# A change to a kernel

A Trainium2 kernel in raw Bass. Each change is traced through the code before it is run; then its result is given, and at the end why.

## The inputs

From the reference program:

~~~python
kernel_name = 'mk_rec_standalone_d1_rec_r8_b08e5a'
~~~

The reference program's inputs, by name, type and shape:

~~~text
r_dense_inputs: float32 [2048, 13]
r_sparse_inputs: int32 [2048, 26]
L0_rec_tables: float32 [26, 12500, 32]
L0_rec_w_z: float32 [26, 32, 256]
L0_rec_w_p: float32 [26, 26, 256]
L0_rec_l_b: float32 [256]
L0_rec_W1: float32 [269, 128]
L0_rec_b1: float32 [128]
L0_rec_Wf: float32 [128, 1]
L0_rec_bf: float32 [1]
~~~

## The kernel

This version passes the check below. Parts that the changes do not touch are left out, as marked.

~~~python
from contextlib import ExitStack
import concourse.bass as bass
from concourse import mybir
F32 = mybir.dt.float32
I32 = mybir.dt.int32
U32 = mybir.dt.uint32
ALU = mybir.AluOpType
ACT = mybir.ActivationFunctionType
AX = mybir.AxisListType
P = 128
# ... lines 11 to 23 stand in the diff
    ND = dense.shape[1]
    _, VOCAB, E = tables.shape
    NP, H = w_low.shape
    H1 = W1.shape[1]
    TILES = BATCH // P
    PER = P // E
    CH = (NF + PER - 1) // PER
    LAST = NF - PER * (CH - 1)
# ... lines 32 to 38 stand in the diff
    STAGES_BEFORE = [sum(len(stages) for stages in STAGES[:p]) for p in range(PHASES + 1)]
    ALL_STAGES = STAGES_BEFORE[PHASES]
    MOVED = CH - 1
    BLOCKS = 3
    PLACES = 3
    BLOCK = PLACES * Q
    LATE = LAST * E
    EARLY = NP - (P - LATE)
    TAIL = BLOCKS
    PAIR_MOVES = [[(0, 3), (TAIL, TAIL + 1)]] * (GROUPS - 1) + [[(c, c + 1) for c in range(TAIL + 1)]]
# ... lines 49 to 72 stand in the diff
        if p == END and g == NF - 1:
            return POOL_25, g + 1
        return 0, g + 1
    def stage_range(p, s):
        first, end = STAGES[p][s]
        return pairs_before(first) + own_range(p, first)[0], pairs_before(end - 1) + own_range(p, end - 1)[1]
    def stage_pairs(p, s):
        first, end = stage_range(p, s)
        return end - first
    def chunk_fields(j):
        return LAST if j == CH - 1 else PER
    def chunk_rows(j):
        return E * chunk_fields(j)
    def unit_of(p, f):
        return next(u for u, (first, end) in enumerate(UNITS[p]) if first <= f < end)
    def pair_move_of(r, c):
        return next(m for m, (first, end) in enumerate(PAIR_MOVES[r]) if first <= c < end)
    def block_rows(c):
        return min(EARLY - BLOCK * c, BLOCK) if c < TAIL else P
    def stage_of(p, f):
        return next(s for s, (first, end) in enumerate(STAGES[p]) if first <= f < end)
    NPAIRS = pairs_before(NF)
# ... lines 95 to 101 stand in the diff
            return ctx.enter_context(nc.sbuf_tensor(name, shape, dt))
        def ps(name, shape):
            return ctx.enter_context(nc.psum_tensor(name, shape, F32))
        def sem(name):
            return ctx.enter_context(nc.semaphore(name))
        raw = sb("raw", [P, TILES, NF], I32)
        wrap = sb("wrap", [P, TILES, NF])
        bounded = sb("bounded", [P, TILES, NF])
        field_start = sb("field_start", [P, NF], I32)
# ... lines 111 to 121 stand in the diff
        lb_col = sb("lb_col", [P, HALVES])
# ... lines 123 to 132 stand in the diff
        pairs = sb("pairs", [P, K, NP])
        pairs_T = sb("pairs_T", [P, TAIL + 1, K, PLACES, Q])
        pair_rows = sb("pair_rows", [P, TAIL + 1, QUADS, K, Q])
        hidden0 = sb("hidden0", [P, HALVES, BANK])
        hidden1 = sb("hidden1", [H1, BANK])
        scores = sb("scores", [1, BATCH])
        passage = nc.dram_tensor("passage", (MOVED, PER, E, QUADS, K * Q), F32).ap()
        ps_copy = ps("ps_copy", [P, COPIES, PER, K, E])
        ps_h0 = ps("ps_h0", [P, HALVES, BANK])
        ps_h1 = ps("ps_h1", [P, BANK])
        ps_end = ps("ps_end", [P, BANK])
# ... lines 144 to 159 left out
        landed = [[sem(f"landed_{p}_{u}") for u in range(len(UNITS[p]))] for p in range(PHASES)]
        copied = sem("copied")
        multiplied = sem("multiplied")
        summed = sem("summed")
        pool_multiplied = sem("pool_multiplied")
        pool_added = sem("pool_added")
        pool_summed = sem("pool_summed")
        passed = [sem(f"passed_{j}") for j in range(MOVED)]
        rows_in = [sem(f"rows_in_{j}") for j in range(MOVED)]
        rows_turned = sem("rows_turned")
        rows_laid = sem("rows_laid")
        pairs_turned = sem("pairs_turned")
        pairs_laid = sem("pairs_laid")
        tail_turned = sem("tail_turned")
        lz_summed = sem("lz_summed")
        lp_summed = sem("lp_summed")
# ... lines 176 to 183 stand in the diff
        scored = sem("scored")
        stored = sem("stored")
        MLP_LOADS = 6
        def last_field_of(c):
            pairs_end = min(BLOCK * (c + 1), EARLY) if c < TAIL else NP
            return next(g for g in range(NF) if pairs_before(g + 1) >= pairs_end)
        def last_field(r, m):
            return last_field_of(PAIR_MOVES[r][m][1] - 1)
# ... lines 192 to 203 stand in the diff
            return laid[:, :, 0:ABREAST[r], :].rearrange("p q t b -> p q (t b)")
        def across(r, bank):
            if ABREAST[r] == K:
                return bank
            return bank[:, 0:WIDTH[r]].rearrange("p (q x) -> p q x", q=QUADS)
        def products(p, s):
            tiles = tiles_of(p)
            return prod[:, (STAGES_BEFORE[p] + s) % PRODS, 0:tiles * stage_pairs(p, s) * E]\
                .rearrange("p (k n e) -> p k n e", k=tiles, e=E)
        block = ctx.enter_context(nc.Block())
        @block.sync
        def _(sp):
            indices = sparse.rearrange("(p t) f -> p t f", t=TILES)
            sp.dma_start(raw[:, 0:FIRST_TILES, :], indices[:, 0:FIRST_TILES, :]).then_inc(raw_in, DMA)
            sp.dma_start(raw[:, FIRST_TILES:, :], indices[:, FIRST_TILES:, :]).then_inc(rest_in, DMA)
            sp.wait_ge(dense_zeroed, 1)
            sp.dma_start(dense_in[:, :, 0:ND], dense.rearrange("(p t) d -> p t d", t=TILES)).then_inc(dense_loaded, DMA)
            wz_rows = w_z.rearrange("f e h -> (f e) h")
            sp.dma_start(wz[:, :, :], wz_rows[0:MOVED * P, :].rearrange("(j p) h -> p j h", p=P)).then_inc(wz_in, DMA)
            sp.dma_start(w_pair[0:LATE, TAIL, :], wz_rows[MOVED * P:, :]).then_inc(wz_in, DMA)
            for w, w_dram in ((w_pair, w_low), (w_back, w_high)):
                sp.dma_start(w[0:BLOCK, 0:BLOCKS, :], w_dram[0:BLOCK * BLOCKS, :].rearrange("(c p) h -> p c h", p=BLOCK))\
                    .then_inc(w_pair_in, DMA)
                sp.dma_start(w[LATE:P, TAIL, :], w_dram[EARLY:NP, :]).then_inc(w_pair_in, DMA)
            sp.dma_start(w1[:, :, :], W1[0:H, :].rearrange("(c p) n -> p c n", p=P)).then_inc(mlp_in, DMA)
            sp.dma_start(w1_dense[:, :], W1[H:H + ND, :]).then_inc(mlp_in, DMA)
            sp.dma_start(wf[:, :], Wf[:, :]).then_inc(mlp_in, DMA)
            with nc.allow_non_contiguous_dma(reason="bias columns, a few hundred values"):
                sp.dma_start(lb_col[:, :], l_b.rearrange("(c p) -> p c", p=P)).then_inc(mlp_in, DMA)
                sp.dma_start(b1_col[:, :], b1.rearrange("(p o) -> p o", o=1)).then_inc(mlp_in, DMA)
            sp.dma_start(bf_one[:, :], bf.rearrange("(p o) -> p o", o=1)).then_inc(mlp_in, DMA)
            for r in range(ROUNDS):
                n = ABREAST[r]
                for j in range(MOVED):
                    sp.wait_ge(rows_turned, CH * r + j + 1)
                    if r:
                        sp.wait_ge(rows_in[j], DMA * r)
                    for q in range(QUADS):
                        sp.dma_start(passage[j, :, :, q, 0:n * Q].rearrange("u e x -> e u x"),
                                     rows_T[Q * q:Q * (q + 1), j, :, 0:n, :].rearrange("p u k b -> p u (k b)"))\
                            .then_inc(passed[j], DMA)
                    if r:
                        sp.wait_ge(lz_summed, MOVED * (r - 1) + j + 1)
# ... lines 247 to 253 stand in the diff
        def _(pool):
            nc.gpsimd.iota(field_start[:, :], pattern=[[VOCAB, NF]], base=0, channel_multiplier=0)\
                .then_inc(start_made, 1)
            nc.gpsimd.memset(ident[:, :], 0.0).then_inc(ident_zero, 1)
            pool.wait_ge(ident_zero, 1)
# ... lines 259 to 303 stand in the diff
                part = (slice(None), slice(first, end), slice(first_field, end_field))
                nc.vector.tensor_scalar(wrap[part], raw[part], 0.0, float(VOCAB), ALU.is_lt, ALU.mult)\
                    .then_inc(wrap_made, 1)
                dve.wait_ge(wrap_made, n)
                nc.vector.scalar_tensor_tensor(out=bounded[part], in0=raw[part], scalar=float(VOCAB - 1),
                                               in1=wrap[part], op0=ALU.min, op1=ALU.add).then_inc(bounded_made, 1)
                dve.wait_ge(bounded_made, n)
                starts = field_start[:, first_field:end_field].rearrange("p (o f) -> p o f", o=1)\
                    .broadcast_to([P, end - first, end_field - first_field])
                nc.vector.scalar_tensor_tensor(out=which[part], in0=bounded[part], scalar=0.0, in1=starts,
                                               op0=ALU.max, op1=ALU.add).then_inc(which_made, 1)
# ... lines 315 to 324 stand in the diff
                start = stage_range(p, s)[0]
# ... lines 326 to 333 stand in the diff
                                                  rows_of(p)[:, low:high, :, :].rearrange("p f k e -> p k f e"),
                                                  ALU.mult)
                ins.then_inc(multiplied, 1)
# ... lines 337 to 349 stand in the diff
                if r:
                    if j < MOVED:
                        dve.wait_ge(passed[j], DMA * QUADS * r)
                    else:
                        dve.wait_ge(rows_laid, r)
                turned, got = rows_T[:, j, 0:n, 0:k, :], rows[:, r % 2, PER * j:PER * j + n, 0:k, :]
                if k == K:
                    turned, got = turned.rearrange("p f k b -> p (f k b)"), got.rearrange("p f k e -> p (f k e)")
# ... lines 358 to 368 stand in the diff
                    nc.vector.transpose(pairs_T[:, first:end, 0:k, :, :].rearrange("p c k u b -> p k c (u b)"),
                                        pairs[:, 0:k, BLOCK * first:BLOCK * end].rearrange("p k (c x) -> p k c x", x=BLOCK))\
                        .then_inc(pairs_turned, 1)
                else:
                    nc.vector.transpose(pairs_T[:, TAIL, 0:k, 0:LAST, :].rearrange("p k u b -> p k (u b)"),
                                        pairs[:, 0:k, EARLY:NP]).then_inc(pairs_turned, 1)
            def lay_tail(r):
                k = ABREAST[r]
                if r:
                    dve.wait_ge(lp_summed, (TAIL + 1) * r)
                for u in range(LAST):
                    for q in range(QUADS // 2):
# ... lines 381 to 390 stand in the diff
            indices(1, 0, FIRST_TILES, 0, FIRST_FIELDS)
            indices(2, 0, FIRST_TILES, FIRST_FIELDS, NF)
            nc.vector.memset(dense_in[:, :, :], 0.0).then_inc(dense_zeroed, 1)
            dve.wait_ge(rest_in, DMA)
            indices(3, FIRST_TILES, TILES, 0, NF)
            dve.wait_ge(dense_turned, 1)
            for u in range(K):
                ins = nc.vector.tensor_scalar(dense_T[:, :, :, u, :],
                                              ps_end[Q * u:Q * u + ND, :].rearrange("d (r q b) -> d r q b", q=QUADS, b=Q),
                                              0.0, None, ALU.max)
            ins.then_inc(dense_made, 1)
            dve.wait_ge(w_pair_in, 4 * DMA)
            nc.vector.tensor_tensor(w_pair[0:BLOCK, 0:BLOCKS, :], w_pair[0:BLOCK, 0:BLOCKS, :],
# ... lines 404 to 426 stand in the diff
                first, end = UNITS[p][u]
                here = UNITS_BEFORE[p] + u
                n = here + 1 - COPIES
                if n >= 0 and n % 2:
                    before = next(q for q in range(PHASES) if n < UNITS_BEFORE[q + 1])
                    last = UNITS[before][n - UNITS_BEFORE[before]][1] - 1
                    act.wait_ge(multiplied, STAGES_BEFORE[before] + stage_of(before, last) + 1)
                act.wait_ge(landed[p][u], DMA * tiles_of(p) * (end - first))
                nc.scalar.copy(ps_copy[:, copy_of(p, u), 0:end - first, 0:tiles_of(p), :],
                               rows_of(p)[:, first:end, :, :]).then_inc(copied, 1)
            def lay_last_rows(r):
# ... lines 438 to 444 stand in the diff
                ins.then_inc(rows_laid, 1)
            def lay_pairs(r, m, u):
                first, end = PAIR_MOVES[r][m]
                if u == 0:
                    act.wait_ge(pairs_turned, NPM * r + m + 1)
                    if r:
                        act.wait_ge(lp_summed, (TAIL + 1) * (r - 1) + end)
                for q in range(QUADS):
                    ins = nc.scalar.copy(pair_rows[Q * u:Q * (u + 1), first:end, q, 0:ABREAST[r], :],
                                         pairs_T[Q * q:Q * (q + 1), first:end, 0:ABREAST[r], u, :])
                if u == PLACES - 1:
                    ins.then_inc(pairs_laid, 1)
            def lay_last_pairs(r):
                act.wait_ge(pairs_turned, NPM * r + len(PAIR_MOVES[r]))
                for u in range(LAST):
                    for q in range(QUADS // 2, QUADS):
                        ins = nc.scalar.copy(pair_rows[LATE + Q * u:LATE + Q * (u + 1), TAIL, q, 0:ABREAST[r], :],
                                             pairs_T[Q * q:Q * (q + 1), TAIL, 0:ABREAST[r], u, :])
                ins.then_inc(pairs_laid, 1)
            def make_hidden0(r):
                if r == 0:
# ... lines 466 to 473 stand in the diff
                act.wait_ge(h1_summed, r + 1)
                if r:
                    act.wait_ge(logit_made, r)
                nc.scalar.activation(hidden1[:, 0:WIDTH[r]], ps_h1[:, 0:WIDTH[r]], ACT.Relu, bias=b1_col[:, 0:1])\
# ... lines 478 to 540 stand in the diff
            pe.wait_ge(dense_loaded, DMA)
            for g in range(TILES // QUADS):
                ins = nc.tensor.transpose(ps_end[:, g * P:(g + 1) * P],
                                          dense_in[:, QUADS * g:QUADS * (g + 1), :].rearrange("p t d -> p (t d)"),
                                          ident[:, :])
            ins.then_inc(dense_turned, 1)
            pe.wait_ge(dense_made, 1)
            def sum_lz(r, j):
                if r == 0 and j == 0:
                    pe.wait_ge(wz_in, DMA * 2)
                if r and j == 0:
                    pe.wait_ge(hidden0_made, HALVES * r)
                pe.wait_ge(rows_in[j], DMA * (r + 1))
                for h in range(HALVES):
                    ins = nc.tensor.matmul(across(r, ps_h0[:, h, :]), wz[:, j, h * P:(h + 1) * P],
                                           side_by_side(r, field_rows[:, j, :, :, :]), start=(j == 0), stop=False)
                ins.then_inc(lz_summed, 1)
            def sum_lp(r, c):
                if r == 0 and c == 0:
                    pe.wait_ge(w_pair_made, 1)
# ... lines 561 to 582 stand in the diff
            def sum_logit(r):
                pe.wait_ge(hidden1_made, r + 1)
                if r:
# ... lines 586 to 684 stand in the diff
    import numpy as _np
    import concourse.bacc as _bacc
    from concourse import mybir as _mybir
    from concourse.bass_utils import run_bass_kernel_spmd as _run
    w_p = _np.asarray(inputs['L0_rec_w_p'])
    places = [(f, g) for g in range(w_p.shape[0]) for f in range(g + 1)]
# ... lines 691 to 708 left out
~~~

## The check

Each version is built for the chip and then run in the instruction-level simulator with its race detector on. The run must end, and the outputs must be finite and agree with the reference within bounds. A version can fail by a data race, a semaphore race, a deadlock, NaN or inf, wrong values, a read of memory that it has not written, or a refusal by the build. The simulator fills memory that was never written with NaN and refuses most reads of bytes that still belong to an earlier tile.

## Change 1, to the kernel above

~~~diff
--- before.py
+++ after.py
@@ -11,13 +11,13 @@
 Q = 32
 BANK = 512
 DMA = 16
-GROUPS = 4
-PHASES = GROUPS + 2
+WIDE = 3
+ABREAST = [4] * WIDE + [2, 2]
+GROUPS = len(ABREAST)
 PLAIN = [(0, 4), (4, 8), (8, 12)] + [(f, f + 2) for f in range(12, 26, 2)]
 ENDING = [(0, 4), (4, 8), (8, 12)] + [(f, f + 2) for f in range(12, 22, 2)] + [(f, f + 1) for f in range(22, 26)]
-UNITS = [PLAIN] * (PHASES - 1) + [ENDING]
-STAGES = [[(0, 4), (4, 8), (8, 10)] + [(f, f + 2) for f in range(10, 24, 2)] + [(24, 25), (25, 26)]] * (GROUPS - 1)\
-    + [PLAIN] * (PHASES - GROUPS) + [ENDING]
+UNITS = [PLAIN] * (GROUPS - 1) + [ENDING]
+STAGES = [[(0, 4), (4, 8), (8, 10)] + [(f, f + 2) for f in range(10, 24, 2)] + [(24, 25), (25, 26)]] * WIDE + [PLAIN, ENDING]
 PAIRS = 351
 def pnn_kernel(nc, dense, sparse, tables, w_z, w_low, w_high, l_b, W1, b1, Wf, bf, out):
     BATCH, NF = sparse.shape
@@ -32,7 +32,9 @@
     HALVES = H // P
     QUADS = P // Q
     K = BANK // P
-    ROUNDS = TILES // K
+    ROUNDS = GROUPS
+    PHASES = GROUPS
+    FIRST_TILE = [sum(ABREAST[:r]) for r in range(GROUPS)]
     FIRST_TILES = K
     FIRST_FIELDS = 2
     UNITS_BEFORE = [sum(len(units) for units in UNITS[:p]) for p in range(PHASES + 1)]
@@ -49,24 +51,14 @@
     NPM = len(PAIR_MOVES[0])
     COPIES = 4
     END = PHASES - 1
-    TILE_RANGE = [(0, K)] * (ROUNDS - 1) + [(0, 2), (2, K - 1), (K - 1, K)]
-    ABREAST = [K] * (ROUNDS - 1) + [K - 1]
     WIDTH = [n * P for n in ABREAST]
-    TURNS = [[("rows", 0), ("rows", 1), ("rows", 2), ("rows", 3)], [("pairs", 0), ("pairs", 1)], [("rows", 4), ("rows", 5)],
-             [("rows", 6)], [("pairs", 2)], [("pairs", 3)]]
-    SLOTS = [turn for turns in TURNS for turn in turns]
-    POOL_24 = 11
-    POOL_25 = 15
+    POOL_24 = 18
+    POOL_25 = 22
     PRODS = 4
     def pairs_before(g):
         return g * (g + 1) // 2
-    def group_of(p):
-        return min(p, ROUNDS - 1)
-    def group_done_before(p):
-        return {1: 0, 2: 1, 3: 2, END: ROUNDS - 1}.get(p)
     def tiles_of(p):
-        first, end = TILE_RANGE[p]
-        return end - first
+        return ABREAST[p]
     def own_range(p, g):
         if p == END and g == NF - 2:
             return 0, g + 1 - POOL_24
@@ -95,7 +87,7 @@
     MOST = max(tiles_of(p) * stage_pairs(p, s) for p in range(PHASES) for s in range(len(STAGES[p])))
     assert E == Q and PER == QUADS and BATCH % (P * K) == 0 and ND <= Q and H1 == P
     assert NPAIRS == NP == PAIRS and BLOCK * (BLOCKS - 1) < EARLY <= BLOCK * BLOCKS and LATE == 2 * Q
-    assert ROUNDS == GROUPS and all(UNITS[p][-1][1] == STAGES[p][-1][1] == NF for p in range(PHASES))
+    assert sum(ABREAST) == TILES and all(UNITS[p][-1][1] == STAGES[p][-1][1] == NF for p in range(PHASES))
     table_rows = tables.rearrange("f v e -> (f v) e")
     with ExitStack() as ctx:
         def sb(name, shape, dt=F32):
@@ -111,11 +103,10 @@
         which = sb("which", [P, TILES, NF], U32)
         ident = sb("ident", [P, P])
         dense_in = sb("dense_in", [P, TILES, Q])
-        dense_T = sb("dense_T", [ND, ROUNDS, QUADS, K, Q])
+        dense_T = sb("dense_T", [ND, TILES // K, QUADS, K, Q])
         wz = sb("wz", [P, MOVED, H])
         w_pair = sb("w_pair", [P, TAIL + 1, H])
-        solo_T = sb("solo_T", [P, len(SLOTS), P])
-        w_back = solo_T[:, :, :].rearrange("p n b -> p (n b)")[:, 0:(TAIL + 1) * H].rearrange("p (c h) -> p c h", h=H)
+        w_back = sb("w_back", [P, TAIL + 1, H])
         w1 = sb("w1", [P, HALVES, H1])
         w1_dense = sb("w1_dense", [ND, H1])
         wf = sb("wf", [H1, 1])
@@ -123,10 +114,8 @@
         b1_col = sb("b1_col", [H1, 1])
         bf_one = sb("bf_one", [1, 1])
         rows = sb("rows", [P, 2, NF, K, E])
-        spare = rows[:, 0, :, :, :].rearrange("p f k e -> p (f k e)")
-        solo_rows = spare[:, 0:NF * E].rearrange("p (f k e) -> p f k e", k=1, e=E)
-        pool_prod = spare[:, NF * E:(NF + POOL_24 + POOL_25) * E].rearrange("p (n e) -> p n e", e=E)
-        solo_pairs = spare[:, (NF + POOL_24 + POOL_25) * E:(NF + POOL_24 + POOL_25) * E + NP].rearrange("p (k n) -> p k n", k=1)
+        pool_prod = rows[:, (END - 1) % 2, :, :, :].rearrange("p f k e -> p (f k e)")[:, 0:ABREAST[END] * (POOL_24 + POOL_25) * E]\
+            .rearrange("p (n e) -> p n e", e=E)
         rows_T = sb("rows_T", [P, CH, PER, K, Q])
         field_rows = sb("field_rows", [P, MOVED, QUADS, K, Q])
         prod = sb("prod", [P, PRODS, MOST * E])
@@ -176,8 +165,7 @@
         hidden0_made = sem("hidden0_made")
         half_summed = sem("half_summed")
         half_made = sem("half_made")
-        solo_turned = sem("solo_turned")
-        solo_laid = sem("solo_laid")
+        last_rows_moved = sem("last_rows_moved")
         h1_summed = sem("h1_summed")
         hidden1_made = sem("hidden1_made")
         logit_made = sem("logit_made")
@@ -192,12 +180,11 @@
         def ps_copy_bank(c):
             return ps_copy[:, c, :, :, :].rearrange("p f k e -> p (f k e)")
         def rows_of(p):
-            first, end = TILE_RANGE[p]
-            return solo_rows[:, :, :, :] if p == END else rows[:, group_of(p) % 2, :, first:end, :]
+            return rows[:, p % 2, :, 0:ABREAST[p], :]
+        def pair_of_last(n):
+            return pool_prod[:, :, :].rearrange("p (k n) e -> p k n e", k=ABREAST[END])[:, :, n, :]
         def copy_of(p, u):
             return (UNITS_BEFORE[p] + u) % COPIES
-        def turns_of(what, c):
-            return next(n for n, turns in enumerate(TURNS) if (what, c) in turns)
         def side_by_side(r, laid):
             if ABREAST[r] == K:
                 return laid.rearrange("p q t b -> p (q t b)")
@@ -247,7 +234,15 @@
                     sp.wait_ge(passed[j], DMA * QUADS * (r + 1))
                     sp.dma_start(field_rows[:, j, :, 0:n, :].rearrange("p q k b -> p q (k b)"),
                                  passage[j, :, :, :, 0:n * Q].rearrange("u e q x -> (u e) q x")).then_inc(rows_in[j], DMA)
-            sp.wait_ge(scored, ROUNDS + 1)
+            r = END
+            sp.wait_ge(rows_turned, CH * (r + 1))
+            sp.wait_ge(lp_summed, (TAIL + 1) * r)
+            for q in range(QUADS // 2):
+                for u in range(LAST):
+                    sp.dma_start(pair_rows[Q * u:Q * (u + 1), TAIL, q, 0:ABREAST[r], :].rearrange("p k b -> p (k b)"),
+                                 rows_T[Q * q:Q * (q + 1), MOVED, u, 0:ABREAST[r], :].rearrange("p k b -> p (k b)"))\
+                        .then_inc(last_rows_moved, DMA)
+            sp.wait_ge(scored, ROUNDS)
             sp.dma_start(out.rearrange("b o -> o b"), scores[:, :]).then_inc(stored, DMA)
             sp.wait_ge(stored, DMA)
         @block.gpsimd
@@ -259,45 +254,50 @@
             nc.gpsimd.affine_select(out=ident[:, :], in_=ident[:, :], compare_op=ALU.not_equal, fill=1.0, base=0,
                                     pattern=[[-1, P]], channel_multiplier=1).then_inc(ident_made, 1)
             for p in range(PHASES):
-                r = group_of(p)
                 if p == 1:
                     pool.wait_ge(which_made, 3)
-                if 2 <= p < ROUNDS or p == END:
-                    done = ROUNDS - 1 if p == END else p - 1
-                    pool.wait_ge(multiplied, STAGES_BEFORE[done])
-                    pool.wait_ge(rows_turned, CH * done)
+                if p >= 2:
+                    pool.wait_ge(multiplied, STAGES_BEFORE[p - 1])
+                    pool.wait_ge(rows_turned, CH * (p - 1))
                 for f in range(NF):
                     if p == 0 and f == 0:
                         pool.wait_ge(which_made, 1)
                     if p == 0 and f == FIRST_FIELDS:
                         pool.wait_ge(which_made, 2)
                     for k in range(tiles_of(p)):
-                        t = K * r + TILE_RANGE[p][0] + k
+                        t = FIRST_TILE[p] + k
                         nc.gpsimd.indirect_dma_start(
                             rows_of(p)[:, f, k, :], None, table_rows,
                             bass.IndirectOffsetOnAxis(ap=which[:, t, f:f + 1], axis=0),
                         ).then_inc(landed[p][unit_of(p, f)], DMA)
-            pool.wait_ge(landed[END][unit_of(END, NF - 2)], DMA)
-            for u in range(unit_of(END, NF - 1 - POOL_24), unit_of(END, NF - 2)):
-                pool.wait_ge(landed[END][u], DMA * (UNITS[END][u][1] - UNITS[END][u][0]))
-            nc.gpsimd.tensor_tensor(pool_prod[:, 0:POOL_24, :], solo_rows[:, NF - 2, :, :].broadcast_to([P, POOL_24, E]),
-                                    solo_rows[:, NF - 1 - POOL_24:NF - 1, 0, :], ALU.mult)
-            pool.wait_ge(landed[END][unit_of(END, NF - 1)], DMA)
-            for u in range(unit_of(END, POOL_25 - 1) + 1):
-                pool.wait_ge(landed[END][u], DMA * (UNITS[END][u][1] - UNITS[END][u][0]))
-            nc.gpsimd.tensor_tensor(pool_prod[:, POOL_24:, :], solo_rows[:, NF - 1, :, :].broadcast_to([P, POOL_25, E]),
-                                    solo_rows[:, 0:POOL_25, 0, :], ALU.mult).then_inc(pool_multiplied, 1)
+            pool.wait_ge(multiplied, STAGES_BEFORE[END])
+            pool.wait_ge(rows_turned, CH * END)
+            n = ABREAST[END]
+            for u in range(unit_of(END, NF - 1 - POOL_24), unit_of(END, NF - 2) + 1):
+                pool.wait_ge(landed[END][u], DMA * n * (UNITS[END][u][1] - UNITS[END][u][0]))
+            for g, start, first, end in ((NF - 2, 0, NF - 1 - POOL_24, NF - 1), (NF - 1, POOL_24, 0, POOL_25)):
+                if g == NF - 1:
+                    pool.wait_ge(landed[END][unit_of(END, g)], DMA * n)
+                    for u in range(unit_of(END, POOL_25 - 1) + 1):
+                        pool.wait_ge(landed[END][u], DMA * n * (UNITS[END][u][1] - UNITS[END][u][0]))
+                own = rows_of(END)[:, g, :, :].rearrange("p k (o e) -> p k o e", o=1)
+                nc.gpsimd.tensor_tensor(pair_of_last(slice(start, start + end - first)), own.broadcast_to([P, n, end - first, E]),
+                                        rows_of(END)[:, first:end, :, :].rearrange("p f k e -> p k f e"), ALU.mult)\
+                    .then_inc(pool_multiplied, 1)
             for added, wide in enumerate((E // 2, E // 4, E // 8, E // 16)):
                 if added:
                     pool.wait_ge(pool_added, added)
                 else:
-                    pool.wait_ge(pool_multiplied, 1)
+                    pool.wait_ge(pool_multiplied, 2)
                 nc.gpsimd.tensor_tensor(pool_prod[:, :, 0:wide], pool_prod[:, :, 0:wide], pool_prod[:, :, wide:2 * wide],
                                         ALU.add).then_inc(pool_added, 1)
             pool.wait_ge(pool_added, 4)
+            pool.wait_ge(pairs_turned, NPM * END)
+            pool.wait_ge(tail_turned, END)
             first = pairs_before(NF - 1) - POOL_24
-            nc.gpsimd.tensor_tensor(solo_pairs[:, :, first:first + POOL_24 + POOL_25].rearrange("p o n -> p n o"),
-                                    pool_prod[:, :, 0:1], pool_prod[:, :, 1:2], ALU.add).then_inc(pool_summed, 1)
+            summed_pairs = pair_of_last(slice(0, POOL_24 + POOL_25))
+            nc.gpsimd.tensor_tensor(pairs[:, 0:n, first:first + POOL_24 + POOL_25].rearrange("p k (n o) -> p k n o", o=1),
+                                    summed_pairs[:, :, :, 0:1], summed_pairs[:, :, :, 1:2], ALU.add).then_inc(pool_summed, 1)
         @block.vector
         def _(dve):
             def indices(n, first, end, first_field, end_field):
@@ -315,10 +315,7 @@
             def multiply(p, s):
                 n = STAGES_BEFORE[p] + s
                 first, end = STAGES[p][s]
-                if p < END:
-                    dve.wait_ge(copied, UNITS_BEFORE[p] + unit_of(p, end - 1) + 1)
-                else:
-                    dve.wait_ge(landed[END][s], DMA * (end - first))
+                dve.wait_ge(copied, UNITS_BEFORE[p] + unit_of(p, end - 1) + 1)
                 if n >= PRODS - 1 and n % 2:
                     dve.wait_ge(summed, n + 1 - PRODS + 1)
                 tiles = tiles_of(p)
@@ -326,8 +323,8 @@
                 for g in range(first, end):
                     u = unit_of(p, g)
                     low, high = own_range(p, g)
-                    own = solo_rows[:, g, :, :] if p == END else ps_copy[:, copy_of(p, u), g - UNITS[p][u][0], 0:tiles, :]
-                    own = own.rearrange("p k (o e) -> p k o e", o=1)
+                    own = ps_copy[:, copy_of(p, u), g - UNITS[p][u][0], 0:tiles, :]\
+                        .rearrange("p k (o e) -> p k o e", o=1)
                     at = pairs_before(g) + low - start
                     ins = nc.vector.tensor_tensor(products(p, s)[:, :, at:at + high - low, :],
                                                   own.broadcast_to([P, tiles, high - low, E]),
@@ -337,13 +334,11 @@
             def add_up(p, s):
                 n = STAGES_BEFORE[p] + s
                 first, end = stage_range(p, s)
-                low, high = TILE_RANGE[p]
                 dve.wait_ge(multiplied, n + 1)
-                if 0 < p < ROUNDS and s == 0:
+                if p and s == 0:
                     dve.wait_ge(pairs_turned, NPM * p)
                     dve.wait_ge(tail_turned, p)
-                into = solo_pairs[:, :, first:end] if p == END else pairs[:, low:high, first:end]
-                nc.vector.tensor_reduce(into, products(p, s), AX.X, ALU.add).then_inc(summed, 1)
+                nc.vector.tensor_reduce(pairs[:, 0:tiles_of(p), first:end], products(p, s), AX.X, ALU.add).then_inc(summed, 1)
             def turn_rows(r, j):
                 n = chunk_fields(j)
                 k = ABREAST[r]
@@ -358,11 +353,12 @@
                 else:
                     turned, got = turned.rearrange("p f k b -> p f (k b)"), got.rearrange("p f k e -> p f (k e)")
                 nc.vector.transpose(turned, got).then_inc(rows_turned, 1)
-            def turn_pairs(p, m):
-                r = group_of(p)
+            def turn_pairs(r, m):
                 k = ABREAST[r]
                 first, end = PAIR_MOVES[r][m]
-                dve.wait_ge(summed, STAGES_BEFORE[p] + stage_of(p, last_field(r, m)) + 1)
+                dve.wait_ge(summed, STAGES_BEFORE[r] + stage_of(r, last_field(r, m)) + 1)
+                if r == END and first == TAIL:
+                    dve.wait_ge(pool_summed, 1)
                 if r:
                     dve.wait_ge(pairs_laid, NPM * (r - 1) + pair_move_of(r - 1, first) + 1)
                 if first < TAIL:
@@ -381,10 +377,10 @@
                         ins = nc.vector.transpose(pair_rows[LATE + Q * u:LATE + Q * (u + 1), TAIL, q, 0:k, :],
                                                   pairs[Q * q:Q * (q + 1), 0:k, EARLY + Q * u:EARLY + Q * (u + 1)])
                 ins.then_inc(tail_turned, 1)
-            def make_solo_half():
+            def make_hidden0_half(r):
                 dve.wait_ge(half_summed, HALVES)
-                dve.wait_ge(h1_summed, ROUNDS)
-                nc.vector.tensor_scalar(hidden0[:, 1, 0:P], ps_h0[:, 1, 0:P], lb_col[:, 1:2], 0.0, ALU.add, ALU.max)\
+                dve.wait_ge(h1_summed, r)
+                nc.vector.tensor_scalar(hidden0[:, 1, 0:WIDTH[r]], ps_h0[:, 1, 0:WIDTH[r]], lb_col[:, 1:2], 0.0, ALU.add, ALU.max)\
                     .then_inc(half_made, 1)
             dve.wait_ge(raw_in, DMA)
             dve.wait_ge(start_made, 1)
@@ -404,23 +400,20 @@
                                     w_back[0:BLOCK, 0:BLOCKS, :], ALU.add)
             nc.vector.tensor_tensor(w_pair[LATE:P, TAIL, :], w_pair[LATE:P, TAIL, :], w_back[LATE:P, TAIL, :], ALU.add)\
                 .then_inc(w_pair_made, 1)
-            for p in range(PHASES):
-                r = group_of(p)
-                group_ends = p + 1 < PHASES and group_done_before(p + 1) is not None
-                for s in range(len(STAGES[p]) + 1):
-                    if s < len(STAGES[p]):
-                        multiply(p, s)
-                        for j in range(CH if group_ends else 0):
-                            if s == stage_of(p, PER * j + chunk_fields(j) - 1):
+            for r in range(ROUNDS):
+                for s in range(len(STAGES[r]) + 1):
+                    if s < len(STAGES[r]):
+                        multiply(r, s)
+                        for j in range(CH):
+                            if s == stage_of(r, PER * j + chunk_fields(j) - 1):
                                 turn_rows(r, j)
                     if s:
-                        add_up(p, s - 1)
-                        for m in range(len(PAIR_MOVES[r]) if group_ends else 0):
-                            if stage_of(p, last_field(r, m)) == s - 1:
-                                turn_pairs(p, m)
-                if group_ends:
-                    lay_tail(r)
-            make_solo_half()
+                        add_up(r, s - 1)
+                        for m in range(len(PAIR_MOVES[r])):
+                            if stage_of(r, last_field(r, m)) == s - 1:
+                                turn_pairs(r, m)
+                lay_tail(r)
+            make_hidden0_half(END)
         @block.scalar
         def _(act):
             def copy_fields(p, u):
@@ -438,7 +431,7 @@
                 act.wait_ge(rows_turned, CH * (r + 1))
                 if r:
                     act.wait_ge(lp_summed, (TAIL + 1) * r)
-                for q in range(QUADS):
+                for q in range(QUADS // 2 if r == END else 0, QUADS):
                     for u in range(LAST):
                         ins = nc.scalar.copy(pair_rows[Q * u:Q * (u + 1), TAIL, q, 0:ABREAST[r], :],
                                              rows_T[Q * q:Q * (q + 1), MOVED, u, 0:ABREAST[r], :])
@@ -466,8 +459,11 @@
                     act.wait_ge(mlp_in, DMA * MLP_LOADS)
                 else:
                     act.wait_ge(h1_summed, r)
-                act.wait_ge(lp_summed, (TAIL + 1) * (r + 1))
-                for h in range(HALVES):
+                if r < END:
+                    act.wait_ge(lp_summed, (TAIL + 1) * (r + 1))
+                else:
+                    act.wait_ge(half_summed, 1)
+                for h in range(HALVES if r < END else 1):
                     nc.scalar.activation(hidden0[:, h, 0:WIDTH[r]], ps_h0[:, h, 0:WIDTH[r]], ACT.Relu, bias=lb_col[:, h:h + 1])\
                         .then_inc(hidden0_made, 1)
             def make_hidden1(r):
@@ -478,63 +474,37 @@
                     .then_inc(hidden1_made, 1)
             def make_scores(r):
                 act.wait_ge(logit_made, r + 1)
-                places = scores[:, :].rearrange("o (q b t) -> o q t b", q=QUADS, t=TILES)[:, :, K * r:K * r + ABREAST[r], :]
+                places = scores[:, :].rearrange("o (q b t) -> o q t b", q=QUADS, t=TILES)\
+                    [:, :, FIRST_TILE[r]:FIRST_TILE[r] + ABREAST[r], :]
                 nc.scalar.activation(places, ps_end[0:1, 0:WIDTH[r]].rearrange("o (q t b) -> o q t b", q=QUADS, b=Q),
                                      ACT.Sigmoid, bias=bf_one[:, 0:1]).then_inc(scored, 1)
-            def lay_solo(n):
-                what, c = TURNS[n][0]
-                wide = P * len(TURNS[n])
-                act.wait_ge(solo_turned, n + 1)
-                if (what, c) == ("pairs", TAIL):
-                    nc.scalar.copy(solo_T[LATE:P, SLOTS.index(("rows", MOVED)), :], ps_copy_bank(n % COPIES)[0:P - LATE, 0:wide])\
-                        .then_inc(solo_laid, 1)
-                else:
-                    high = chunk_rows(c) if what == "rows" else block_rows(c)
-                    slot = SLOTS.index((what, c))
-                    nc.scalar.copy(solo_T[0:high, slot:slot + len(TURNS[n]), :].rearrange("p n b -> p (n b)"),
-                                   ps_copy_bank(n % COPIES)[0:high, 0:wide]).then_inc(solo_laid, 1)
-            def make_solo_scores():
-                act.wait_ge(half_summed, 1)
-                act.wait_ge(h1_summed, ROUNDS)
-                nc.scalar.activation(hidden0[:, 0, 0:P], ps_h0[:, 0, 0:P], ACT.Relu, bias=lb_col[:, 0:1])\
-                    .then_inc(hidden0_made, 1)
-                act.wait_ge(h1_summed, ROUNDS + 1)
-                act.wait_ge(logit_made, ROUNDS)
-                nc.scalar.activation(hidden1[:, 0:P], ps_h1[:, 0:P], ACT.Relu, bias=b1_col[:, 0:1]).then_inc(hidden1_made, 1)
-                act.wait_ge(logit_made, ROUNDS + 1)
-                nc.scalar.activation(scores[:, :].rearrange("o (p t) -> o p t", t=TILES)[:, :, TILES - 1],
-                                     ps_end[0:1, 0:P], ACT.Sigmoid, bias=bf_one[:, 0:1]).then_inc(scored, 1)
-            for p in range(END):
-                r = group_done_before(p)
+            for p in range(ROUNDS):
                 for u, (first, end) in enumerate(UNITS[p]):
                     copy_fields(p, u)
-                    if r is not None:
+                    if p:
                         if first == 0:
-                            lay_last_pairs(r)
+                            lay_last_pairs(p - 1)
                         if first == 8:
-                            make_hidden0(r)
+                            make_hidden0(p - 1)
                         if first == 12:
-                            make_hidden1(r)
+                            make_hidden1(p - 1)
                         if first == 14:
-                            make_scores(r)
-                    if p == END - 1 and first in (16, 22):
-                        for v in range(PLACES):
-                            lay_pairs(ROUNDS - 1, (16, 22).index(first), v)
-                if p < ROUNDS - 1:
-                    for u in range(PLACES):
-                        lay_pairs(p, 0, u)
-                    lay_last_rows(p)
-            r = ROUNDS - 1
-            for v in range(PLACES):
-                lay_pairs(r, 2, v)
-            lay_last_rows(r)
-            lay_last_pairs(r)
-            make_hidden0(r)
-            make_hidden1(r)
-            make_scores(r)
-            for n in range(len(TURNS)):
-                lay_solo(n)
-            make_solo_scores()
+                            make_scores(p - 1)
+                    if p == END:
+                        if first == 16:
+                            lay_pairs(p, 0, 0)
+                            lay_pairs(p, 0, 1)
+                        if first == 18:
+                            lay_pairs(p, 0, 2)
+                        if 22 <= first < 25:
+                            lay_pairs(p, 1, first - 22)
+                for u in range(PLACES):
+                    lay_pairs(p, len(PAIR_MOVES[p]) - 2, u)
+                lay_last_rows(p)
+            lay_last_pairs(END)
+            make_hidden0(END)
+            make_hidden1(END)
+            make_scores(END)
         @block.tensor
         def _(pe):
             pe.wait_ge(ident_made, 1)
@@ -561,22 +531,35 @@
                 pe.wait_ge(pairs_laid, NPM * r + pair_move_of(r, c) + 1)
                 if c == TAIL:
                     pe.wait_ge(rows_laid, r + 1)
+                    if r == END:
+                        pe.wait_ge(last_rows_moved, DMA * QUADS // 2 * LAST)
                     pe.wait_ge(tail_turned, r + 1)
                 n = block_rows(c)
                 for h in range(HALVES):
                     ins = nc.tensor.matmul(across(r, ps_h0[:, h, :]), w_pair[0:n, c, h * P:(h + 1) * P],
                                            side_by_side(r, pair_rows[:, c, :, :, :])[0:n], start=False, stop=(c == TAIL))
-                ins.then_inc(lp_summed, 1)
+                    if r == END and c == TAIL:
+                        ins.then_inc(half_summed, 1)
+                if r < END or c < TAIL:
+                    ins.then_inc(lp_summed, 1)
+            def dense_of(r):
+                group, tile = FIRST_TILE[r] // K, FIRST_TILE[r] % K
+                if ABREAST[r] == K:
+                    return dense_T[:, group, :, :, :].rearrange("d q t b -> d (q t b)")
+                return dense_T[:, group, :, tile:tile + ABREAST[r], :].rearrange("d q t b -> d q (t b)")
             def sum_dense(r):
                 if r == 0:
                     pe.wait_ge(mlp_in, DMA * MLP_LOADS)
                 else:
                     pe.wait_ge(hidden1_made, r)
-                nc.tensor.matmul(across(r, ps_h1[:, :]), w1_dense[:, :], side_by_side(r, dense_T[:, r, :, :, :]),
+                nc.tensor.matmul(across(r, ps_h1[:, :]), w1_dense[:, :], dense_of(r),
                                  start=True, stop=False)
             def sum_h1(r):
                 for h in range(HALVES):
-                    pe.wait_ge(hidden0_made, HALVES * r + h + 1)
+                    if r == END and h:
+                        pe.wait_ge(half_made, 1)
+                    else:
+                        pe.wait_ge(hidden0_made, HALVES * r + h + 1)
                     ins = nc.tensor.matmul(ps_h1[:, 0:WIDTH[r]], w1[:, h, :], hidden0[:, h, 0:WIDTH[r]],
                                            start=False, stop=(h == HALVES - 1))
                 ins.then_inc(h1_summed, 1)
@@ -586,99 +569,19 @@
                     pe.wait_ge(scored, r)
                 nc.tensor.matmul(ps_end[0:1, 0:WIDTH[r]], wf[:, :], hidden1[:, 0:WIDTH[r]], start=True, stop=True)\
                     .then_inc(logit_made, 1)
-            def turn_solo(what, c):
-                n = turns_of(what, c)
-                if (what, c) == ("rows", 0):
-                    pe.wait_ge(multiplied, STAGES_BEFORE[END])
-                if n >= COPIES:
-                    pe.wait_ge(solo_laid, n - COPIES + 1)
-                if what == "rows":
-                    for u, (first, end) in enumerate(UNITS[END]):
-                        if first < PER * c + chunk_fields(c) and end > PER * c:
-                            pe.wait_ge(landed[END][u], DMA * (end - first))
-                    came = solo_rows[:, PER * c:PER * c + chunk_fields(c), 0, :].rearrange("p f e -> p (f e)")
-                    wide = chunk_rows(c)
-                else:
-                    pe.wait_ge(summed, STAGES_BEFORE[END] + stage_of(END, last_field_of(c)) + 1)
-                    if c == TAIL:
-                        pe.wait_ge(pool_summed, 1)
-                    start, end = (BLOCK * c, BLOCK * c + block_rows(c)) if c < TAIL else (EARLY, NP)
-                    came = solo_pairs[:, 0, start:end]
-                    wide = end - start
-                at = P * TURNS[n].index((what, c))
-                ins = nc.tensor.transpose(ps_copy_bank(n % COPIES)[0:wide, at:at + P], came, ident[:, :])
-                if (what, c) == TURNS[n][-1]:
-                    ins.then_inc(solo_turned, 1)
-            def sum_solo(what, c):
-                starts = (what, c) == ("rows", 0)
-                pe.wait_ge(solo_laid, turns_of(what, c) + 1)
-                if starts:
-                    pe.wait_ge(hidden0_made, HALVES * ROUNDS)
-                slot = SLOTS.index((what, c))
-                last = what == "pairs" and c == TAIL
-                if what == "rows":
-                    weights, came = wz[:, c, :], solo_T[:, slot, :]
-                elif last:
-                    weights, came = w_pair[:, TAIL, :], solo_T[:, SLOTS.index(("rows", MOVED)), :]
-                else:
-                    weights, came = w_pair[0:block_rows(c), c, :], solo_T[0:block_rows(c), slot, :]
-                for h in range(HALVES):
-                    ins = nc.tensor.matmul(ps_h0[:, h, 0:P], weights[:, h * P:(h + 1) * P], came, start=starts, stop=last)
-                    if last:
-                        ins.then_inc(half_summed, 1)
-            def sum_solo_dense():
-                pe.wait_ge(hidden1_made, ROUNDS)
-                nc.tensor.matmul(ps_h1[:, 0:P].rearrange("p (q b) -> p q b", b=Q), w1_dense[:, :],
-                                 dense_T[:, ROUNDS - 1, :, K - 1, :], start=True, stop=False)
-            def sum_solo_h1():
-                pe.wait_ge(hidden0_made, HALVES * ROUNDS + 1)
-                nc.tensor.matmul(ps_h1[:, 0:P], w1[:, 0, :], hidden0[:, 0, 0:P], start=False, stop=False)
-                pe.wait_ge(half_made, 1)
-                nc.tensor.matmul(ps_h1[:, 0:P], w1[:, 1, :], hidden0[:, 1, 0:P], start=False, stop=True).then_inc(h1_summed, 1)
-            def sum_solo_logit():
-                pe.wait_ge(hidden1_made, ROUNDS + 1)
-                pe.wait_ge(scored, ROUNDS)
-                nc.tensor.matmul(ps_end[0:1, 0:P], wf[:, :], hidden1[:, 0:P], start=True, stop=True).then_inc(logit_made, 1)
-            for r in range(ROUNDS - 1):
+            for r in range(ROUNDS):
                 for j in range(MOVED):
                     sum_lz(r, j)
-                sum_dense(r)
-                for c in range(TAIL + 1):
-                    sum_lp(r, c)
+                    if j == MOVED - BLOCKS:
+                        sum_dense(r)
+                    if r == END and j >= MOVED - BLOCKS:
+                        sum_lp(r, j - (MOVED - BLOCKS))
+                if r < END:
+                    for c in range(BLOCKS):
+                        sum_lp(r, c)
+                sum_lp(r, TAIL)
                 sum_h1(r)
                 sum_logit(r)
-            r = ROUNDS - 1
-            for j in range(MOVED):
-                sum_lz(r, j)
-                if j == MOVED - BLOCKS:
-                    sum_dense(r)
-                if j >= MOVED - BLOCKS:
-                    sum_lp(r, j - (MOVED - BLOCKS))
-            turn_solo("rows", 0)
-            sum_lp(r, TAIL)
-            turn_solo("rows", 1)
-            sum_h1(r)
-            sum_logit(r)
-            sum_solo_dense()
-            turn_solo("rows", 2)
-            turn_solo("rows", 3)
-            for c in range(PER):
-                sum_solo("rows", c)
-            turn_solo("rows", 4)
-            turn_solo("pairs", 0)
-            turn_solo("pairs", 1)
-            sum_solo("pairs", 0)
-            sum_solo("pairs", 1)
-            turn_solo("rows", 5)
-            sum_solo("rows", 4)
-            sum_solo("rows", 5)
-            turn_solo("rows", 6)
-            turn_solo("pairs", 2)
-            sum_solo("pairs", 2)
-            turn_solo("pairs", 3)
-            sum_solo("pairs", 3)
-            sum_solo_h1()
-            sum_solo_logit()
 _INS = ['r_dense_inputs', 'r_sparse_inputs', 'L0_rec_tables', 'L0_rec_w_z', 'w_low', 'w_high', 'L0_rec_l_b',
         'L0_rec_W1', 'L0_rec_b1', 'L0_rec_Wf', 'L0_rec_bf']
 def kernel(**inputs):
~~~

### Trace

1. The diff in order.
- Module constants: `ABREAST = [4,4,4,2,2]`, `GROUPS = 5`; UNITS and STAGES regrouped.
- Kernel constants: PHASES = ROUNDS = 5, `FIRST_TILE`, POOL_24 = 18, POOL_25 = 22; TURNS and SLOTS go.
- Buffers: `w_back` gets its own tensor, `dense_T` has TILES//K groups, `pool_prod` overlays `rows[:, 1]`, the solo tensors go.
- Semaphores: `solo_*` go, `last_rows_moved` comes.
- SP: four SBUF-to-SBUF DMAs into `pair_rows[.., TAIL, 0:2]`.
- Pool: every phase gathers; two products, four adds, a final add into `pairs`.
- DVE: all rounds alike; the last tail turn waits on `pool_summed`; half of hidden0.
- ACT: copies in all phases, END `lay_pairs` spread over units, `make_hidden0(END)` on h = 0 only.
- PE: solo code gone; `sum_dense` moved to j == 3; END interleaves `sum_lp`; `half_summed` at the END tail.

2. Constants. NF = 26, CH = 7, LAST = 2, LATE = 64, EARLY = 351-64 = 287. Stages per phase are 12,12,12,10,12; units 10,10,10,10,12. FIRST_TILE = 0,4,8,12,14, and the sum 16 meets the assert. MOST stays 4*47 = 188, since the two-tile phases give at most 2*51 = 102. `prod` does not grow. The landed semaphores fall from 62 to 52. With H = 256, `w_back` adds 4096 bytes and `solo_T` (11*512 = 5632) goes, so space falls.

3. Can gathers overwrite rows still in use? p = 4 fills `rows[:, 0]`, last used by phase 2. It waits `multiplied` 36 and `rows_turned` 21. ACT reads of phase 2 precede its multiplies through `copied`. p = 3 waits for phase 1 likewise. p = 1 uses a fresh half after `which_made` 3, and phase 0 needs only tiles 0..3, made by the first two index steps. Closed.

4. `pool_prod` takes 2*40*32 = 2560 of the 3328 elements of `rows[:, 1]`, which is phase 3's home. Does anyone still read it? Pool waits `multiplied, STAGES_BEFORE[END]` = 46 and `rows_turned` 28. Every phase 3 copy is behind `copied` and hence behind those multiplies. `rows_of(END)` is half 0, so inputs and output are disjoint.

5. Pool inputs. For g = 24 it reads fields 7..24: units 1..10 are waited with DMA*2*fields, for example 128 for unit 1 and 32 for unit 10. For g = 25 it adds unit 11 and units 0..7, covering fields 0..21. Operands are [P,2,18,32] and [P,2,22,32], three free dims, all SBUF. `pool_multiplied` 2 precedes the adds; each add waits for the previous one, which the Trainium skill's GPSIMD page would demand only across cores, yet the waits exist anyway.

6. Pool output. Widths 16, 8, 4, 2 leave two partial sums, added into pairs 307..346. `own_range` leaves DVE 300..306 for field 24 and 347..350 for field 25. The union covers 300..350 exactly. WAR: Pool waits `pairs_turned` 8 and `tail_turned` 4, so round 3's readers are done. In END, moves 0..2 read up to 287 only. The tail turn waits `pool_summed` 1, and `lay_tail` follows it in DVE order behind the same wait. No cycle: Pool's waits concern round 3.

7. Bank reuse in `ps_copy`. At unit `here`, n = here-3 odd waits for unit n; an even n needs unit n-1, waited one unit before. For (22,23) of END here = 48, n = 45, unit (16,18) in phase 4, already multiplied without help from ACT's later copies. The product slots wait `summed` n-2 on odd n, covering stage n-3 as well. Both hold across phase boundaries.

8. Counts of pair moves. Rounds 0..3 give two each, so END starts at 8. `turn_pairs(4, m)` waits `pairs_laid` 7 for first = 0,1,2 and 8 for the tail. last_field_of gives 13, 19, 23, 25. ACT at first == 16 waits `pairs_turned` 9: DVE needs only stage (14,16) multiplied, already copied. At first == 22 it waits 10, needing stage (20,22), copied before. After the loop `lay_pairs(4,2,u)` brings `pairs_laid` to 11, and `lay_last_pairs` to 12. PE waits 9,10,11,12. For r < END index len-2 = 0, as wanted.

9. New DMAs on SP. Are the source and destination ready? `rows_turned` 35 puts all chunks of END in `rows_T`; `lp_summed` 16 says PE has read round 3's tail. Destination partitions 0..63, q 0 and 1; ACT writes q 2 and 3 there, DVE and ACT write 64..127. `last_rows_moved` target is 16*4//2*2 = 64, four DMAs of 16. As the Trainium skill's DMA page states, only the full count proves landing; PE waits for the full sum of all four. Each AP is 32 partitions by 64 contiguous elements, the same mapping as the ACT copy.

10. Does moving `sum_dense` make a cycle? At round r, j = 3 PE waits `hidden1_made` r, made by ACT in phase r at first == 12. But `sum_logit(r-1)` already waited `hidden1_made` r, so nothing new is blocked for r > 0; round 0 waits only for loads. SP round r needs `lz_summed` of round r-1. In END, `sum_lp(4,0)` before `sum_lz(4,4)` delays nobody: no END `lz_summed` is awaited. `ps_h1` and `ps_h0` are separate banks, with one start per group.

11. The hidden halves. `half_summed` rises per tail matmul; ACT waits 1 and reads bank h = 0 while PE writes bank h = 1. DVE waits 2, reads bank 1. By the Trainium skill's PSUM page, different banks do not collide. `hidden0` is free by `h1_summed` 4 on both. PE waits `hidden0_made` 9 and `half_made` 1. `lb_col` reaches DVE through PE's `mlp_in` wait. `lp_summed` ends at 19; its largest wait is 16.

12. Layout. `dense_of(3)` takes group 3, tiles 0:2, `dense_of(4)` tiles 2:4, q by 64 columns, matching `across`. `make_scores` writes tiles 12..13 and 14..15 with (q t b) reading; every score is written. `scored` reaches 5 and SP waits 5.

13. No fault was met. The riskiest new access is Pool's write into `pairs` beside DVE, closed by `pool.wait_ge(tail_turned, END)` and `dve.wait_ge(pool_summed, 1)`. The forecast is a pass, with some doubt left to the omitted lines.

Verdict before the run: it passes the check (chance of passing: 88 in 100).

### Result

The version passed the check. It also gave the right result on a Trainium2 chip.

## Why change 1 passed

A near version failed with a data race:

~~~text
RaceCondition: Single-core race (core 0)
WRITE(pairs) without proper synchronization with prior op READ(pairs) which is DVE instruction #214, but this WRITE is only synchronized with DVE instructions through #210.
Prior Instruction I-2016 : DVE StreamTranspose wait:S[pairs_laid]>=6 out=[dt.float32@pairs_T_set+1152:[[1536, 128], [96, 2], [1, 64]]] in=[dt.float32@pairs_set+287:[[1404, 128], [351, 2], [1, 64]]]  update:S[pairs_turned]++1
[cut]
~~~

From that version to this one:

~~~diff
--- before.py
+++ after.py
@@ -293,4 +293,6 @@
                                         ALU.add).then_inc(pool_added, 1)
             pool.wait_ge(pool_added, 4)
+            pool.wait_ge(pairs_turned, NPM * END)
+            pool.wait_ge(tail_turned, END)
             first = pairs_before(NF - 1) - POOL_24
             summed_pairs = pair_of_last(slice(0, POOL_24 + POOL_25))
~~~

The easiest place to break is Pool's last add. It writes columns 307 to 346 of `pairs[:, 0:n, ...]`, which round 3 also used. DVE reads columns 287 to 350 there in the tail transpose of `turn_pairs(3, 1)`, and again in `lay_tail(3)`.

Pool's older waits, `multiplied` 46 and `rows_turned` 28, end at the last `turn_rows` of round 3. By the printed loop, an `add_up`, `turn_pairs(3, 0)`, another `add_up` and the tail transpose follow it. That is four instructions on, which fits the message: synchronized through #210, reader #214. Its wait `pairs_laid>=6`, its input offset 287 and its two tiles identify round 3's tail turn. That #210 is `turn_rows(3, 6)` is likely, since the message does not name it.

The near version lacks `pool.wait_ge(pairs_turned, NPM * END)` and `pool.wait_ge(tail_turned, END)`. Here they demand 8 and 4, which cover both readers. Both counts are reached in round 3, before DVE waits for `pool_summed`, so no cycle forms.

The rule comes from the message: a write must be ordered after another engine's prior reads of the same data, here by semaphore waits. In the other direction, `dve.wait_ge(pool_summed, 1)` orders END's tail turn after Pool's write. DVE's own sums fill 300 to 306 and 347 to 350, disjoint from Pool's.

The trace in hindsight. The forecast was right. Step 6 decided it: it set Pool's columns 307..346 against round 3's readers and closed them with `pairs_turned` 8 and `tail_turned` 4. Step 13 named the same write as the riskiest access, and the near version's race confirms that choice.

Step 2 takes H = 256; its 4096 bytes rest on that, while 5632 bytes for `solo_T` recounts as 11*512. The pass settles the doubt over omitted lines for the simulator, including the `last_rows_moved` total of 64 and the END interleaving. The separate chip run gave the right result.

To carry over. When a last group's partial work moves to Pool and writes into a buffer shared with earlier rounds, check that Pool waits for the previous round's last readers of that buffer, not only for the readers of its own inputs and scratch.
